# A change to a kernel

A Trainium2 kernel in raw Bass. Each change is traced through the code before it is run; then its result is given, and at the end why.

## The inputs

From the reference program:

~~~python
kernel_name = 'mk_prb_d1_jaxref_r8_603534'
_drawn_inputs = setup_inputs
def setup_inputs(seed: int=0):
    np.random.seed(seed)
    _w = jnp.asarray
    def _L0_attn_setup():
        import jax, jax.numpy as jnp
        import numpy as np
        N_HEAD = 16
        MIN_CTX = 32
        FULL_CTX = 128
        def _pruning_ratio(T):
            if T < MIN_CTX:
                return 1.0
            if T >= FULL_CTX:
                return 0.2
            progress = (T - MIN_CTX) / (FULL_CTX - MIN_CTX)
            return 0.5 - 0.3 * progress
        key = jax.random.key(seed)
        ks = jax.random.split(key, 3)
        B, T, C = (2, 256, 128)
        x = jax.random.normal(ks[0], (B, T, C), jnp.float32)
        w_attn = jax.random.normal(ks[1], (3 * C, C), jnp.float32) * 0.02
        b_attn = jnp.zeros((3 * C,), jnp.float32)
        w_proj = jax.random.normal(ks[2], (C, C), jnp.float32) * 0.02
        b_proj = jnp.zeros((C,), jnp.float32)
        return {'x': x, 'w_attn': w_attn, 'b_attn': b_attn, 'w_proj': w_proj, 'b_proj': b_proj}
    _L0_attn_in = _L0_attn_setup()
    def _L0_ffn_setup():
        import jax, jax.numpy as jnp
        import numpy as np
        B, S, D_MODEL, D_FF, E, R, TOP_K = (4, 256, 128, 512, 8, 16, 2)
        key = jax.random.key(seed)
        ks = jax.random.split(key, 9)
        sd = 1.0 / np.sqrt(D_MODEL)
        return {'hidden_states': jax.random.normal(ks[0], (B, S, D_MODEL), jnp.float32), 'wi': jax.random.normal(ks[1], (D_FF, D_MODEL), jnp.float32) * sd, 'bi': jax.random.normal(ks[2], (D_FF,), jnp.float32) * 0.01, 'wo': jax.random.normal(ks[3], (D_MODEL, D_FF), jnp.float32) * (1.0 / np.sqrt(D_FF)), 'bo': jax.random.normal(ks[4], (D_MODEL,), jnp.float32) * 0.01, 'lora_A': jax.random.normal(ks[5], (E, R, D_MODEL), jnp.float32) * sd, 'lora_B': jax.random.normal(ks[6], (E, D_FF, R), jnp.float32) * 0.02, 'gate_w': jax.random.normal(ks[7], (E, D_MODEL), jnp.float32) * sd, 'gate_b': jax.random.normal(ks[8], (E,), jnp.float32) * 0.01}
    _L0_ffn_in = _L0_ffn_setup()
    _d = {'L0_attn_x': _L0_attn_in['x'], 'L0_attn_w_attn': _L0_attn_in['w_attn'], 'L0_attn_b_attn': _L0_attn_in['b_attn'], 'L0_attn_w_proj': _L0_attn_in['w_proj'], 'L0_attn_b_proj': _L0_attn_in['b_proj'], 'L0_ffn_wi': _L0_ffn_in['wi'], 'L0_ffn_bi': _L0_ffn_in['bi'], 'L0_ffn_wo': _L0_ffn_in['wo'], 'L0_ffn_bo': _L0_ffn_in['bo'], 'L0_ffn_lora_A': _L0_ffn_in['lora_A'], 'L0_ffn_lora_B': _L0_ffn_in['lora_B'], 'L0_ffn_gate_w': _L0_ffn_in['gate_w'], 'L0_ffn_gate_b': _L0_ffn_in['gate_b']}
    _x0 = _d['L0_attn_x']
    _d['L0_attn_x'] = jax.random.normal(jax.random.fold_in(jax.random.key(seed), 1), (8, 512, 128), dtype=_x0.dtype)
    del _x0
    return _d
def setup_inputs(seed=0):
    import zlib
    import numpy as np
    out = dict(_drawn_inputs(seed))
    spreads = {'L0_attn_b_attn': (0.0, 0.531), 'L0_attn_b_proj': (0.0, 0.1)}
    factors = {'L0_attn_w_attn': 8.0,
     'L0_attn_w_proj': 3.586,
     'L0_ffn_bi': 8.0,
     'L0_ffn_bo': 6.371,
     'L0_ffn_gate_b': 23.412}
    for name, (base, spread) in spreads.items():
        noise = np.random.default_rng([zlib.crc32(name.encode()), seed]).standard_normal(out[name].shape)
        drawn = base * np.exp(spread * noise) if base else spread * noise
        out[name] = jnp.asarray(drawn.astype(out[name].dtype))
    for name, factor in factors.items():
        out[name] = (out[name] * factor).astype(out[name].dtype)
    return out
~~~

## The kernel

This version passes the check below. Parts that the changes do not touch are left out, as marked.

~~~python
from contextlib import ExitStack
import concourse.bass as bass
from concourse import mybir
F32 = mybir.dt.float32
BF16 = mybir.dt.bfloat16
ALU = mybir.AluOpType
ACT = mybir.ActivationFunctionType
AX = mybir.AxisListType.X
P = 128
B, T, C = 8, 512, 128
XN = 4
STEPS = 4
NH, HD = 16, 8
NA = T // P
HALF = ((0, 1), (2, 3))
FF, NE, R = 512, 8, 16
NF = FF // P
KEEP = max(1, int(T * 0.2)) - 1
SCALE = 1.0 / HD ** 0.5
EPS = 1e-5
BIG = 1.0e30
MARK = -3.0e38
FAST = 2
SLACK = 8 * FAST
HALVINGS = 8
REACH = 1.25
AIM = KEEP - SLACK / 2 + 0.5
PADS = SLACK
ROUNDS = -(-KEEP // 8)
WIDE = PADS + T
VW = HD + 1
OW = 512 // NH
Q_PART = (0, 0, 1, 1, 0, 2)
K_PART = (0, 1, 0, 1, 2, 0)
ROWS = 96
UNITS = [(a, h, 4 // w) for a, w in ((0, 1), (1, 2), (2, 4), (3, 4)) for h in range(0, NH, 4 // w)]
NU = len(UNITS)
LAST = [max(u for u in range(NU) if UNITS[u][0] == a) for a in range(NA)]
HEADS_TO = [sum(x[2] for x in UNITS[:u + 1]) for u in range(NU)]
OFF = [P * a * (a + 1) // 2 for a in range(NA + 1)]
FOFF = [sum(T - P * x for x in range(c)) for c in range(NA + 1)]
NS_RING, NT_RING, NM_RING = 3, 2, 2
NA_RING, NP_RING = 6, 6
LAG_T, LAG_P = 3, 4
OUT_LAG, OT_LAG, YT_LAG = 1, 2, 4
TAIL = 13
QUAD = 4
GROUPS = NH // QUAD
GROUP_OF = [GROUPS * a + h // QUAD for a, h, g in UNITS]
ENDS_GROUP = [u + 1 == NU or GROUP_OF[u + 1] != GROUP_OF[u] for u in range(NU)]
PLACE_OF = {(a, h + j): (u, (a + 1) * j) for u, (a, h, g) in enumerate(UNITS) for j in range(g)}
NG = NA * GROUPS
HIDDEN_AT = (14, 17, 20, 23)
FFN_JOBS = [("z", 1, "act"), ("mask0", 3, "dve"), ("mask1", 4, "dve")] + \
    [(f"h{f}{j}", HIDDEN_AT[f] + j, "act") for f in range(NF) for j in range(2)] + \
    [("down0", 28, "dve"), ("down1", 30, "dve")]
ATT_JOBS = [(f"ot{a}", LAST[a] + LAG_P + OT_LAG, "dve") for a in range(NA)] + \
    [(f"yt{a}", LAST[a] + LAG_P + YT_LAG, "act") for a in range(NA)] + \
    [("proj0", 40, "dve"), ("proj1", LAST[3] + LAG_P + YT_LAG + 2, "dve")]
PREP_AT = {
# ... lines 61 to 68 left out
    "under_narrow": (38, 30), "under_wide": (38, 30), "reach": (38, 31),
    "marks_narrow": (38, 34), "marks_wide": (38, 34),
    "top0_narrow": (39, 35), "top0_wide": (39, 35), "replace0_narrow": (39, 36), "replace0_wide": (39, 37),
    "top1_narrow": (39, 37), "top1_wide": (39, 38), "replace1_narrow": (39, 39), "replace1_wide": (39, 40),
    "flag": (40, 41),
    "mask_0": (40, 42), "mask_1": (40, 45), "mask_2": (40, 48), "mask_3": (40, 50),
}
SECOND_AT = {
    "moments": 23, "root": 23, "norm": 24, "xt": 26, "q": 27, "k": 29, "gate": 30, "route": 31, "choices": 32,
    "share": 34, "rest_q": 28, "second_q": 29, "third_q": 30, "rest_k": 30, "second_k": 31, "third_k": 32,
}
PREP_JOBS = [("xt", "act"), ("q", "act"), ("k", "act"), ("gate", "dve"), ("v", "dve")] + \
    [(f"s{c}", "act") for c in range(NA)] + [(f"f{a}", "dve") for a in range(NA)] + [("flag", "dve")]
EARLY = ("moments", "root", "norm", "xt", "q", "k", "rest_q", "second_q", "third_q", "rest_k", "second_k", "third_k",
         "gate", "route", "choices", "share")
NW = 14
SETUP_JOBS = [("w_attn", 0), ("small", 7), ("rows", 7), ("w_in", 12), ("w_out", 12), ("lora_b", 12)]
class Plan:
    def __init__(self, steps, preps, setup):
        self.setup = setup
        self.late = range(preps)
        self.early = range(0 if setup else 1, preps + 1)
        jobs = [(o, (name, 0), "act") for name, o in SETUP_JOBS] if setup else []
        for k in range(steps):
            jobs += [(NU * k + o, (name, k), who) for name, o, who in FFN_JOBS + ATT_JOBS]
        jobs += [(self.slot(name, n), (name, n), who) for name, who in PREP_JOBS
                 for n in (self.early if name in EARLY else self.late)]
        jobs.sort(key=lambda x: x[0])
        self.at, self.number, self.place, self.reads, self.last = {}, {}, {}, {}, []
        counts = {"act": 0, "dve": 0}
        for i, (t, key, who) in enumerate(jobs):
            self.at.setdefault(t, []).append(key)
            self.number[key] = i
            if key[0][0] == "h" and key[0][2] == "1":
                self.place[key] = self.place[key[0][:2] + "0", key[1]]
                self.last[self.place[key]] = key
            else:
                self.place[key] = len(self.last)
                self.last.append(key)
            counts[who] += 1
            self.reads[key] = (who, counts[who])
    def slot(self, name, n):
        if n not in (self.early if name in EARLY else self.late):
            return None
        if self.setup:
            return PREP_AT[name][0] if n == 0 else SECOND_AT[name]
        return PREP_AT[name][1] + NU * n
def build(nc, x, w_attn, b_attn, w_proj, b_proj, wi, bi, wo, bo, lora_a, lora_b, gate_w, gate_b, out):
    ctx = ExitStack()
    with ctx:
        def sb(name, shape, dt=F32):
            return ctx.enter_context(nc.sbuf_tensor(name, shape, dt))
        def sem(name):
            return ctx.enter_context(nc.semaphore(name))
# ... lines 123 to 219 left out
        def bank(name):
            return ctx.enter_context(nc.psum_tensor(name, [P, 512], F32))
# ... lines 222 to 225 left out
        names = ["w_in", "x_in", "const", "w_prep", "scored", "masked", "shifted", "turned", "weighed",
                 "summed", "taken", "m_full", "act_read", "dve_read", "varred", "rooted", "xn_done",
                 "limited", "ruled", "centred", "split", "stacked", "less_done", "exp_done",
                 "hot_wide", "scanned", "nf_done", "halved", "counted", "rested", "parted", "again",
                 "selected", "mask_done", "h_sum", "stored", "dve_chain", "pool_chain",
                 "act_chain", "sel", "zeroed", "zeroed_1", "w_first", "w_rows"]
        s = {n: sem(n) for n in names}
        w_in, x_in, const, w_prep = s["w_in"], s["x_in"], s["const"], s["w_prep"]
        scored, masked, shifted, turned = s["scored"], s["masked"], s["shifted"], s["turned"]
        weighed, summed, taken = s["weighed"], s["summed"], s["taken"]
        m_full, act_read, dve_read = s["m_full"], s["act_read"], s["dve_read"]
        varred, rooted, xn_done, split, stacked = s["varred"], s["rooted"], s["xn_done"], s["split"], s["stacked"]
        less_done, exp_done, hot_wide = s["less_done"], s["exp_done"], s["hot_wide"]
        scanned, nf_done, selected, mask_done = s["scanned"], s["nf_done"], s["selected"], s["mask_done"]
        h_sum, stored = s["h_sum"], s["stored"]
        dve_chain, pool_chain, act_chain, sel = s["dve_chain"], s["pool_chain"], s["act_chain"], s["sel"]
        zeroed, halved, counted, rested, parted = s["zeroed"], s["halved"], s["counted"], s["rested"], s["parted"]
        zeroed_1, w_first, w_rows = s["zeroed_1"], s["w_first"], s["w_rows"]
        again, limited, ruled, centred = s["again"], s["limited"], s["ruled"], s["centred"]
        x_d = x.rearrange("b (a p) c -> b p a c", p=P)
        out_d = out.rearrange("b (a p) c -> b p a c", p=P)
        def run_block(i, steps, preps, setup=False):
            plan = Plan(steps, preps, setup)
            into = (lambda n: n % 2) if setup else (lambda n: (n + 1) % 2)
            x_into = (lambda n: n % XN) if setup else (lambda n: (n + 1) % XN)
            at = plan.slot
            nth = (lambda n: n) if setup else (lambda n: n - 1)
            end = NU * max(steps, 1) + TAIL
            def full(name, k):
                return plan.number[name, k] + 1
            def wait_full(eng, name, k):
                eng.wait_ge(m_full, full(name, k))
            def wait_read(eng, name, k):
                who, n = plan.reads[name, k]
                eng.wait_ge(act_read if who == "act" else dve_read, n)
            def groups_to(u):
                return NG * (u // NU) + GROUP_OF[u % NU] + 1
            def m_bank(name, k):
                return ps_m[plan.place[name, k] % NM_RING]
            with nc.Block() as block:
                def store(sp, k, part):
                    wait_read(sp, ("proj0", "proj1")[part], k)
                    lo, hi = ((0, NA - 1), (NA - 1, NA))[part]
                    b = i * STEPS + k
                    sp.dma_start(out_d[bass.ds(b, 1), :, lo:hi, :].rearrange("o p a c -> p (o a) c"),
                                 res[:, lo:hi, :]).then_inc(stored, 16)
                @block.sync
                def _(sp):
                    if setup:
                        sp.dma_start(xs[:, 0, :, :], x_d[0]).then_inc(x_in, 16)
                        sp.dma_start(raw_attn, w_attn.rearrange("(t p) c -> p t c", p=P)).then_inc(w_first, 16)
                        sp.dma_start(raw_bqk[:, :], b_attn[0:2 * P].rearrange("(t p) -> t p", p=P)).then_inc(w_first, 16)
                        sp.dma_start(raw_wi, wi.rearrange("(f p) c -> p f c", p=P)).then_inc(w_in, 16)
                        sp.dma_start(raw_wo, wo).then_inc(w_in, 16)
                        for f in range(NF):
                            sp.dma_start(raw_b[:, f], lora_b[:, P * f:P * f + P, :].rearrange("e p r -> p e r"))\
                                .then_inc(w_in, 16)
                        sp.dma_start(raw_a, lora_a.rearrange("e r c -> (e r) c")).then_inc(w_in, 16)
                        sp.dma_start(raw_wp, w_proj).then_inc(w_in, 16)
                        sp.dma_start(raw_gate[:, :], gate_w).then_inc(w_in, 16)
                        sp.dma_start(raw_bi[:, :], bi.rearrange("(f p) -> f p", p=P)).then_inc(w_in, 16)
                        sp.dma_start(bias_row[:, 0:P], b_attn[2 * P:3 * P].rearrange("(o p) -> o p", o=1))\
                            .then_inc(w_in, 16)
                        sp.dma_start(bias_row[:, P:P + NE], gate_b.rearrange("(o p) -> o p", o=1)).then_inc(w_in, 16)
                        sp.dma_start(bias2[:, 0, :], b_proj.rearrange("(o p) -> o p", o=1)).then_inc(w_in, 16)
                        sp.dma_start(bias2[:, 1, :], bo.rearrange("(o p) -> o p", o=1)).then_inc(w_in, 16)
                    def fetch(n):
                        if nth(n) >= 1:
                            sp.wait_ge(x_in, 16 * nth(n))
                        if n >= XN - 1:
                            wait_read(sp, "down1", n - (XN - 1))
                        if setup:
                            b = n
                        elif n + 1 < STEPS:
                            b = i * STEPS + (n + 1)
                        else:
                            b = (n + 1 - STEPS) + (B - STEPS) - i * (B - STEPS)
                        sp.dma_start(xs[:, x_into(n), :, :],
                                     x_d[bass.ds(b, 1)].rearrange("o p a c -> p (o a) c")).then_inc(x_in, 16)
                    def make_stacks(n):
                        if not setup:
                            sp.wait_ge(scored, NU * n)
                        for t in range(2):
                            if setup:
                                sp.wait_ge((zeroed, zeroed_1)[n], 2)
                            sp.wait_ge(split, 2 * nth(n) + t + 1)
                            stack, part = ((qs, Q_PART), (ks, K_PART))[t]
                            for j in range(len(part)):
                                sp.dma_start(stack[8 * j:8 * j + 8, into(n), :, :], parts[:, t, part[j], :])\
                                    .then_inc(stacked, 16)
                    fetch(1)
                    if setup:
                        make_stacks(0)
                        sp.wait_ge(w_prep, 3)
                        for j in range(2):
                            sp.dma_start(bias_rows[0:3, j, :, :], bias_part[:, j, :, :, :]).then_inc(w_rows, 16)
                        sp.wait_ge(w_rows, 32)
                    for k in range(steps):
                        if k >= 1:
                            make_stacks(k)
                            store(sp, k - 1, 1)
                        if k + 2 <= preps:
                            fetch(k + 2)
                        store(sp, k, 0)
                    make_stacks(preps)
                    if steps:
                        store(sp, steps - 1, 1)
                        sp.wait_ge(stored, 32 * steps)
                    sp.wait_ge(stacked, 192 * len(plan.early))
                @block.gpsimd
                def _(pool):
                    chain = [0]
                    def link(ins):
                        chain[0] += 1
                        ins.then_inc(pool_chain, 1)
                        pool.wait_ge(pool_chain, chain[0])
                    if setup:
                        link(nc.gpsimd.memset(ident[:, :], 0.0))
                        nc.gpsimd.affine_select(out=ident[:, :], in_=ident[:, :], compare_op=ALU.not_equal, fill=1.0,
                                                base=0, pattern=[[-1, P]], channel_multiplier=1).then_inc(const, 1)
                        link(nc.gpsimd.memset(minus_half[:, :], -0.5))
                        link(nc.gpsimd.memset(half_mark[:, :], -MARK / 2))
                        link(nc.gpsimd.memset(not_first[:, :], 1.0))
                        link(nc.gpsimd.affine_select(out=not_first[:, 0:1], in_=not_first[:, 0:1],
                                                     compare_op=ALU.is_gt, fill=0.0, base=0, pattern=[[0, 1]],
                                                     channel_multiplier=1))
# ... lines 352 to 357 left out
                        link(nc.gpsimd.iota(query[:, :], pattern=[[P, NA]], base=1, channel_multiplier=1,
                                            allow_small_or_imprecise_dtypes=True))
                        link(nc.gpsimd.iota(pad_no[:, :, :], pattern=[[0, NA], [1, PADS]], base=0, channel_multiplier=0,
                                            allow_small_or_imprecise_dtypes=True))
                        nc.gpsimd.memset(va[:, :, :, :], 1.0).then_inc(const, 1)
                    def pool_prepares(n, t):
                        if setup and n == 0 and t == at("third_k", 0) + 1:
                            for stack in (qs, ks):
                                nc.gpsimd.memset(stack[:, 1].rearrange("p h t -> p (h t)").bitcast(F32), 0.0)\
                                    .then_inc(zeroed_1, 1)
                        if t == at("root", n):
                            pool.wait_ge(varred, nth(n) + 1)
                            if setup:
                                pool.wait_ge(pool_chain, chain[0])
                            nc.gpsimd.tensor_tensor(rstd[:, :], var[:, :], minus_half[:, :], ALU.pow).then_inc(rooted, 1)
                            pool.wait_ge(rooted, nth(n) + 1)
                            nc.gpsimd.tensor_tensor(shift[:, :], minus_mean[:, :], rstd[:, :], ALU.mult).then_inc(centred, 1)
                        for j in range(2):
                            if t == at(("rest_q", "rest_k")[j], n):
                                wait_read(pool, ("q", "k")[j], n)
                                if n >= 1 and not setup:
                                    wait_full(pool, f"h{NF - 1}1", n - 1)
                                nc.gpsimd.tensor_tensor(rest[:, j, :], qk32[:, j, :], parts[:, j, 0, :], ALU.subtract)\
                                    .then_inc(rested, 1)
                            if t == at(("third_q", "third_k")[j], n):
                                pool.wait_ge(parted, 2 * nth(n) + j + 1)
                                nc.gpsimd.tensor_tensor(parts[:, j, 2, :], rest[:, j, :], parts[:, j, 1, :],
                                                        ALU.subtract).then_inc(split, 1)
                        for a in range(NA):
                            if t == at(f"s{a}", n):
# ... lines 388 to 399 left out
                            link(nc.gpsimd.affine_select(out=edge, in_=edge, compare_op=ALU.not_equal, fill=0.0,
                                                         base=0, pattern=[[-1, P]], channel_multiplier=1))
                            if not setup:
                                pool.wait_ge(masked, NH * NA * n)
                            nc.gpsimd.tensor_tensor(mask[:, into(n), OFF[a]:OFF[a + 1]], nf[:, OFF[a]:OFF[a + 1]],
                                                    work[:, a, PADS:PADS + P * (a + 1)], ALU.subtract)\
                                .then_inc(mask_done, 1)
                    for t in range(end):
                        k, o = divmod(t, NU)
                        if k < steps:
                            a, h0, g = UNITS[o]
                            w = P * (a + 1)
                            for j in range(g):
                                col = ar[:, t % NA_RING, w * j:w * j + w]
                                pool.wait_ge(masked, NH * NA * k + HEADS_TO[o] - g + j + 1)
                                nc.gpsimd.tensor_scalar(col, col, -1.0, mx[:, t % NA_RING, j:j + 1], ALU.mult, ALU.add)\
                                    .then_inc(shifted, 1)
                        for n in range(preps + 1):
                            pool_prepares(n, t)
                        if k < steps:
                            for f in range(NF):
                                if o == dict((n, q) for n, q, _ in FFN_JOBS)[f"h{f}1"] + 1:
# ... lines 422 to 427 left out
                def _(act):
                    chain = [0]
                    def link(ins):
                        chain[0] += 1
                        ins.then_inc(act_chain, 1)
                    def copy(dst, src, name, k, last=True, **kw):
                        ins = nc.scalar.activation(dst, src, ACT.Identity, **kw)
                        ins.then_inc(act_read if last else act_chain, 1)
                    def weights(name):
                        m = m_bank(name, 0)
                        if name == "w_attn":
                            copy(wq[:, :].rearrange("c (d h) -> c d h", d=HD),
                                 m[:, 0:128].rearrange("c (h d) -> c d h", d=HD), name, 0, False)
                            copy(wk[:, :].rearrange("c (d h) -> c d h", d=HD),
                                 m[:, 128:256].rearrange("c (h d) -> c d h", d=HD), name, 0, False)
                            copy(wv[:, :], m[:, 256:384], name, 0, False)
                            copy(bqk_col[:, 0:1], m[:, 384:385], name, 0, False, scale=SCALE)
                            copy(bqk_col[:, 1:2], m[:, 385:386], name, 0)
                        elif name == "w_in":
# ... lines 447 to 451 left out
                        elif name == "small":
                            copy(a_t[:, :], m[:, 0:128], name, 0, False)
                            copy(wp_t[:, :], m[:, 128:256], name, 0, False)
                            copy(gate_t[:, :], m[:, 256:264], name, 0, False)
                            copy(bi_col[:, :], m[:, 264:268], name, 0)
                        elif name == "rows":
                            copy(bias_b[:, :], m[:, 0:P + NE], name, 0)
                    def act_prepares(n, t):
# ... lines 460 to 466 left out
                        if t == at("choices", n):
                            act.wait_ge(less_done, nth(n) + 1)
                            nc.scalar.activation(expd[:, :, :], less[:, :, :], ACT.Exp).then_inc(exp_done, 1)
                            if n >= 1 and not setup:
                                wait_full(act, "mask1", n - 1)
                            for j in range(2):
# ... lines 473 to 480 left out
                        for a in range(NA):
                            if t == at(f"mask_{a}", n):
                                act.wait_ge(selected, n + 1)
                                data = work[:, a, PADS:PADS + P * (a + 1)]
                                nc.scalar.activation(data, data, ACT.Relu, bias=half_mark[:, :])\
                                    .then_inc(limited, 1)
                        r, odd = divmod(t - at("search", n), 2) if n in plan.late else (-1, 0)
                        if 0 <= r < HALVINGS and not odd:
                            act.wait_ge(halved, (HALVINGS + 1) * n + r + 1)
# ... lines 490 to 495 left out
                    for t in range(end):
                        k, o = divmod(t, NU)
                        for name, n in plan.at.get(t, []):
                            if plan.reads[name, n][0] != "act":
                                continue
                            wait_full(act, name, n)
# ... lines 502 to 504 left out
                            elif name == "xt":
                                if n >= 1 and not setup:
                                    wait_full(act, f"h{NF - 1}1", n - 1)
                                copy(xnt[:, into(n), :], m[:, :], name, n)
                            elif name in ("q", "k"):
                                j = ("q", "k").index(name)
                                if nth(n) >= 1:
                                    act.wait_ge(split, 2 * nth(n))
                                    act.wait_ge(stacked, 192 * nth(n))
                                if setup:
                                    wait_read(act, "w_attn", 0)
                                copy(qk32[:, j, :], m[:, :], name, n, False, bias=bqk_col[:, j:j + 1],
                                     scale=(SCALE, 1.0)[j])
                                copy(parts[:, j, 0, :], m[:, :], name, n, bias=bqk_col[:, j:j + 1],
                                     scale=(SCALE, 1.0)[j])
                            elif name[0] == "s":
                                j = int(name[1])
                                if n >= 1:
                                    act.wait_ge(scanned, NA * (n - 1) + j + 1)
                                if setup:
                                    act.wait_ge(const, 2)
                                w = T - P * j
                                nc.scalar.activation(s0[:, FOFF[j]:FOFF[j] + w], m[:, 0:w], ACT.Relu,
                                                     scale=not_first[:, min(j, 1):min(j, 1) + 1]).then_inc(act_read, 1)
                            elif name == "z":
                                if n >= 1:
# ... lines 531 to 543 left out
                        u = t - LAG_T
                        if 0 <= u < NU * steps:
                            a, h0, g = UNITS[u % NU]
                            act.wait_ge(turned, u + 1)
# ... lines 548 to 550 left out
                            nc.scalar.activation(pr[:, u % NP_RING, 0:w], ps_t[u % NT_RING][:, 0:w], ACT.Exp, scale=-1.0)\
                                .then_inc(weighed, 1)
                        for kk in range(steps):
                            for a in range(NA):
                                if t == NU * kk + LAST[a] + LAG_P + OUT_LAG:
# ... lines 556 to 558 left out
                                    nc.scalar.activation(out_t[:, :], ps_o[:, :], ACT.Identity).then_inc(taken, 1)
                        for n in range(preps + 1):
                            act_prepares(n, t)
                @block.tensor
                def _(pe):
                    def fill(name, n):
                        i_place = plan.place[name, n]
                        if i_place >= NM_RING:
                            wait_read(pe, *plan.last[i_place - NM_RING])
                        m = m_bank(name, n)
                        c = into(n)
# ... lines 570 to 592 left out
                        elif name == "rows":
                            pe.wait_ge(w_prep, 2)
                            last = nc.tensor.matmul(m[:, 0:P + NE], ones[0:1, 0:P], bias_row[:, :], start=True, stop=True)
                        elif name == "xt":
                            pe.wait_ge(xn_done, NA * (nth(n) + 1))
                            for a in range(NA):
                                last = nc.tensor.transpose(m[:, P * a:P * a + P], xn[:, a, :], ident[:, :])
                        elif name in ("q", "k"):
                            wait_read(pe, "xt", n)
                            last = nc.tensor.matmul(m[:, :], (wq if name == "q" else wk)[:, :], xnt[:, c, :],
                                                    start=True, stop=True)
                        elif name == "v":
# ... lines 605 to 673 left out
                    def score(u):
# ... lines 675 to 682 left out
                        for j in range(g):
                            last = nc.tensor.matmul(ps_s[u % NS_RING][:, w * j:w * j + w], qs[:, k % 2, h0 + j, P * a:P * a + P],
                                                    ks[:, k % 2, h0 + j, 0:w], start=True, stop=True)
                        last.then_inc(scored, 1)
                    def turn(u):
                        k, o = divmod(u, NU)
                        a, h0, g = UNITS[o]
                        pe.wait_ge(shifted, NH * NA * k + HEADS_TO[o])
                        if u >= NT_RING:
                            pe.wait_ge(weighed, u - NT_RING + 1)
                        for j in range(g * (a + 1)):
                            last = nc.tensor.transpose(ps_t[u % NT_RING][:, P * j:P * j + P],
                                                       ar[:, u % NA_RING, P * j:P * j + P], ident[:, :])
                        last.then_inc(turned, 1)
# ... lines 697 to 713 left out
                    for t in range(end):
                        for name, n in plan.at.get(t, []):
                            fill(name, n)
                        if t < NU * steps:
                            score(t)
                        if 0 <= t - LAG_T < NU * steps:
                            turn(t - LAG_T)
                        if 0 <= t - LAG_P < NU * steps and ENDS_GROUP[(t - LAG_P) % NU]:
                            weigh(t - LAG_P)
                @block.vector
                def _(dve):
                    chain = [0]
                    def link(ins):
                        chain[0] += 1
                        ins.then_inc(dve_chain, 1)
                        dve.wait_ge(dve_chain, chain[0])
                    def constants():
# ... lines 731 to 748 left out
                        link(nc.vector.reciprocal(reach[:, :], query[:, :]))
                        link(nc.vector.tensor_scalar(reach[:, :], reach[:, :], REACH * KEEP, 1.0, ALU.mult, ALU.min))
                        link(nc.vector.tensor_scalar(all_low[:, :], query[:, :], KEEP + 0.5, None, ALU.is_lt))
                        for a in range(NA):
                            w = P * (a + 1)
                            link(nc.vector.memset(few[:, a:a + 1], float(w - AIM if a < 2 else w - 2 * AIM)))
                    def moments(n):
                        c = into(n)
# ... lines 757 to 770 left out
                    def wide(col):
                        return col.rearrange("p (a o) -> p a o", o=1).to_broadcast([P, NA, NE])
                    def choose(j):
                        link(nc.vector.tensor_reduce(best[:, j, :], logit[:, :, :], AX, ALU.max))
                        link(nc.vector.tensor_tensor(eq[:, :, :], logit[:, :, :], wide(best[:, j, :]), ALU.is_equal))
                        link(nc.vector.tensor_tensor(tie[:, :, :], eq[:, :, :], rank[:, :, :], ALU.mult))
                        link(nc.vector.tensor_reduce(best[:, 2 + j, :], tie[:, :, :], AX, ALU.max))
                        ins = nc.vector.tensor_tensor(hot[:, j], tie[:, :, :], wide(best[:, 2 + j, :]), ALU.is_equal)
                        return ins
                    def route(n):
                        wait_full(dve, "gate", n)
                        if setup:
                            wait_read(dve, "rows", 0)
                        if nth(n) >= 1:
                            dve.wait_ge(hot_wide, 2 * nth(n))
                        m = m_bank("gate", n)
                        nc.vector.tensor_tensor(
                            logit[:, :, :], m[:, 0:NA * NE].rearrange("p (a e) -> p a e", e=NE),
                            bias_b[:, P:P + NE].rearrange("p (o e) -> p o e", o=1).to_broadcast([P, NA, NE]), ALU.add)\
                            .then_inc(dve_read, 1)
                        dve.wait_ge(dve_read, plan.reads["gate", n][1])
                        link(choose(0))
                    def route_second(n):
                        link(nc.vector.tensor_tensor(less[:, :, 0:NE], logit[:, :, :], wide(best[:, 0, :]), ALU.subtract))
                        link(nc.vector.tensor_scalar(eq[:, :, :], hot[:, 0], -BIG, None, ALU.mult))
                        link(nc.vector.tensor_tensor(logit[:, :, :], logit[:, :, :], eq[:, :, :], ALU.add))
                        link(choose(1))
                        link(nc.vector.tensor_tensor(hot[:, 1], hot[:, 1], hot[:, 0], ALU.subtract))
                        nc.vector.tensor_tensor(less[:, :, NE:NE + 1].rearrange("p a o -> p (a o)"), best[:, 1, :],
                                                best[:, 0, :], ALU.subtract).then_inc(less_done, 1)
                    def share(n):
                        dve.wait_ge(exp_done, nth(n) + 1)
                        link(nc.vector.tensor_reduce(den[:, :], expd[:, :, 0:NE], AX, ALU.add))
                        link(nc.vector.reciprocal(den[:, :], den[:, :]))
                        c = into(n)
                        link(nc.vector.tensor_scalar(vsum[:, c, :], expd[:, :, NE:NE + 1].rearrange("p a o -> p (a o)"),
                                                     1.0, None, ALU.add))
                        link(nc.vector.tensor_tensor(vsum[:, c, :], vsum[:, c, :], den[:, :], ALU.mult))
                    def forget(n, j):
                        if j == 0 and n >= 1:
                            wait_full(dve, f"f{NA - 1}", n - 1)
                        w = T - P * j
                        link(nc.vector.memset(ft[:, FOFF[j]:FOFF[j] + 1], 0.0))
                        dve.wait_ge(ruled, NA * n + j + 1)
                        nc.vector.tensor_tensor_scan(ft[:, FOFF[j] + 1:FOFF[j] + w], ones[:, 0:w - 1],
                                                     s0[:, FOFF[j]:FOFF[j] + w - 1], 0.0, ALU.mult, ALU.add)\
                            .then_inc(scanned, 1)
                    def search_start(n):
                        dve.wait_ge(dve_read, plan.reads[f"f{NA - 1}", n][1])
                        link(nc.vector.tensor_tensor(step_to[:, :], greatest[:, :], reach[:, :], ALU.mult))
                        for r in range(HALVINGS):
                            chain[0] += 1
                            nc.vector.tensor_scalar(halves[:, r, :], step_to[:, :], 0.5 ** (r + 1), None, ALU.mult)\
                                .then_inc(dve_chain, 1)
                        dve.wait_ge(dve_chain, chain[0])
                        nc.vector.tensor_copy(cut[:, :], halves[:, 0, :]).then_inc(halved, 1)
                    def search_count(n, r):
                        dve.wait_ge(halved, (HALVINGS + 1) * n + r + 1)
                        if r == 0:
                            dve.wait_ge(nf_done, NA * (n + 1))
                            if n >= 1:
                                dve.wait_ge(mask_done, NA * n)
                        for a in (0, 1):
                            w = P * (a + 1)
                            chain[0] += 1
                            nc.vector.tensor_scalar(work[:, a, PADS:PADS + w], nf[:, OFF[a]:OFF[a + 1]], cut[:, a:a + 1],
                                                    None, ALU.is_lt, ALU.add, accum_out=above[:, a:a + 1])\
                                .then_inc(dve_chain, 1)
                    def search_step(n, r):
                        dve.wait_ge(dve_chain, chain[0])
                        dve.wait_ge(counted, 2 * HALVINGS * n + 2 * (r + 1))
                        link(nc.vector.tensor_tensor(step_to[:, :], above[:, :], few[:, :], ALU.is_ge))
                        link(nc.vector.scalar_tensor_tensor(out=step_to[:, :], in0=step_to[:, :], scalar=-0.5,
                                                            in1=halves[:, r, :], op0=ALU.add, op1=ALU.mult))
                        nc.vector.tensor_tensor(cut[:, :], cut[:, :], step_to[:, :], ALU.add).then_inc(halved, 1)
                    def under_threshold(n, tiles):
                        if 0 in tiles:
                            dve.wait_ge(halved, (HALVINGS + 1) * (n + 1))
                            link(nc.vector.scalar_tensor_tensor(out=cut[:, :], in0=all_low[:, :], scalar=-BIG / 10,
                                                                in1=cut[:, :], op0=ALU.mult, op1=ALU.add))
                        for a in tiles:
                            chain[0] += 1
                            nc.vector.tensor_scalar(work[:, a, PADS:PADS + P * (a + 1)], nf[:, OFF[a]:OFF[a + 1]],
                                                    cut[:, a:a + 1], None, ALU.is_ge, ALU.add,
                                                    accum_out=count[:, a:a + 1]).then_inc(dve_chain, 1)
                    def in_reach():
                        dve.wait_ge(dve_chain, chain[0])
                        link(nc.vector.tensor_scalar(bad[:, 0, :], count[:, :], KEEP + 0.5, None, ALU.is_gt))
                        link(nc.vector.scalar_tensor_tensor(out=bad[:, 1, :], in0=all_low[:, :], scalar=1000.0,
                                                            in1=count[:, :], op0=ALU.mult, op1=ALU.add))
                        link(nc.vector.tensor_scalar(bad[:, 1, :], bad[:, 1, :], KEEP - SLACK - 0.5, None, ALU.is_lt))
                        nc.vector.tensor_tensor(bad[:, 0, :], bad[:, 0, :], bad[:, 1, :], ALU.add).then_inc(sel, 1)
                        link(nc.vector.tensor_scalar(count[:, :], count[:, :], SLACK - KEEP, None, ALU.add))
                        link(nc.vector.tensor_tensor(pads01[:, :, :], pad_no[:, :, :],
                                                     count[:, :].rearrange("p (a o) -> p a o", o=1)
                                                     .to_broadcast([P, NA, PADS]), ALU.is_lt))
                        link(nc.vector.tensor_scalar(work[:, :, 0:PADS], pads01[:, :, :], 3.1e38, MARK, ALU.mult, ALU.add))
                    def marks(tiles):
                        for a in tiles:
                            chain[0] += 1
                            data = work[:, a, PADS:PADS + P * (a + 1)]
                            nc.vector.scalar_tensor_tensor(out=data, in0=data, scalar=MARK, in1=nf[:, OFF[a]:OFF[a + 1]],
                                                           op0=ALU.mult, op1=ALU.add).then_inc(dve_chain, 1)
                        dve.wait_ge(dve_chain, chain[0])
                    def eight_largest(tiles):
                        dve.wait_ge(dve_chain, chain[0])
                        for a in tiles:
                            chain[0] += 1
                            nc.vector.max(top8[:, a, :], work[:, a, 0:PADS + P * (a + 1)]).then_inc(dve_chain, 1)
                    def replace_largest(tiles):
                        dve.wait_ge(dve_chain, chain[0])
                        for a in tiles:
                            chain[0] += 1
                            row = work[:, a, 0:PADS + P * (a + 1)]
                            nc.vector.match_replace(row, top8[:, a, :], row, MARK).then_inc(dve_chain, 1)
                    def rounds_from_scratch(n):
                        wait_full(dve, "flag", n)
                        nc.vector.tensor_reduce(flag[:, :], m_bank("flag", n)[0:1, 0:NA], AX, ALU.add).then_inc(dve_read, 1)
                        dve.wait_ge(dve_read, plan.reads["flag", n][1])
                        dve.wait_ge(dve_chain, chain[0])
                        link(nc.vector.tensor_copy(flag_i[:, :], flag[:, :]))
                        failed = dve.value_load(flag_i[0:1, 0:1])
                        with dve.If(failed > 0):
                            dve.sem_clear(again)
                            nc.vector.memset(work[:, :, 0:PADS], MARK).then_inc(again, 1)
# ... lines 896 to 900 left out
                            dve.wait_ge(again, 2 + NA)
                            with dve.Fori(0, ROUNDS):
                                dve.sem_clear(again)
                                for a in range(NA):
# ... lines 905 to 910 left out
                        nc.vector.memset(flag[:, :], 0.0).then_inc(selected, 1)
                    if setup:
                        dve.wait_ge(w_first, 32)
                        nc.vector.tensor_copy(bqk_dh[:, :].rearrange("t (d h) -> t d h", d=HD),
                                              raw_bqk[:, :].rearrange("t (h d) -> t d h", d=HD)).then_inc(w_prep, 1)
                    for t in range(end):
                        k, o = divmod(t, NU)
                        for name, n in plan.at.get(t, []):
                            if plan.reads[name, n][0] != "dve":
                                continue
                            m = m_bank(name, n)
                            if name == "v":
                                wait_full(dve, name, n)
                                if setup:
                                    wait_read(dve, "rows", 0)
                                    dve.wait_ge(const, 2)
# ... lines 927 to 931 left out
                                        m[:, P * a:P * a + P].rearrange("p (h d) -> p h d", d=HD),
                                        bias_b[:, 0:P].rearrange("p (h d) -> p h d", d=HD), ALU.add)
                                ins.then_inc(dve_read, 1)
                            elif name == "gate":
                                route(n)
                            elif name == "flag":
                                rounds_from_scratch(n)
                            elif name[0] == "f":
                                a = int(name[1])
                                wait_full(dve, name, n)
                                if n >= 1 and a == 0:
                                    dve.wait_ge(mask_done, NA * n)
                                nc.vector.tensor_scalar(nf[:, OFF[a]:OFF[a + 1]], m[:, 0:P * (a + 1)], -1.0, None,
                                                        ALU.mult, ALU.min, accum_out=greatest[:, a:a + 1])\
                                    .then_inc(dve_read, 1)
                            elif name[0:4] == "mask":
                                j = int(name[4])
                                wait_full(dve, name, n)
                                wait_read(dve, "z", n)
                                if n >= 1:
                                    wait_full(dve, f"h{NF - 1}1", n - 1)
                                    dve.wait_ge(split, 2 * n)
                                nc.vector.tensor_tensor(zm[:, j, :], m[:, :], z[:, :], ALU.mult).then_inc(dve_read, 1)
                            elif name[0:4] == "down":
                                wait_full(dve, name, n)
                                for a in HALF[int(name[4])]:
                                    ins = nc.vector.scalar_tensor_tensor(
                                        out=down[:, a, :], in0=m[:, P * a:P * a + P], scalar=vsum[:, n % 2, a:a + 1],
                                        in1=xs[:, n % XN, a, :], op0=ALU.mult, op1=ALU.add)
                                ins.then_inc(dve_read, 1)
                            elif name[0:2] == "ot":
                                a = int(name[2])
                                wait_full(dve, name, n)
                                if n >= 1:
                                    wait_full(dve, f"yt{a}", n - 1)
                                o3 = m[:, :].rearrange("p (h d) -> p h d", d=OW)
                                link(nc.vector.reciprocal(rec[:, :].rearrange("p (h o) -> p h o", o=1),
                                                          o3[:, :, HD:VW]))
                                nc.vector.tensor_tensor(
                                    y[:, a, :, :], o3[:, :, 0:HD],
                                    rec[:, :].rearrange("p (h o) -> p h o", o=1).to_broadcast([P, NH, HD]), ALU.mult)\
                                    .then_inc(dve_read, 1)
                            elif name[0:4] == "proj":
# ... lines 975 to 979 left out
                                nc.vector.tensor_tensor(res[:, lo:hi, :].rearrange("p a c -> p (a c)"),
                                                        m[:, 0:P * (hi - lo)],
                                                        down[:, lo:hi, :].rearrange("p a c -> p (a c)"), ALU.add)\
                                    .then_inc(dve_read, 1)
                        if k < steps:
                            a, h0, g = UNITS[o]
                            w = P * (a + 1)
# ... lines 987 to 991 left out
                            for j in range(g):
                                nc.vector.tensor_tensor_reduce(
                                    out=ar[:, t % NA_RING, w * j:w * j + w], in0=ps_s[t % NS_RING][:, w * j:w * j + w],
                                    in1=mask[:, k % 2, OFF[a]:OFF[a + 1]], scale=1.0, scalar=MARK, op0=ALU.add, op1=ALU.max,
                                    accum_out=mx[:, t % NA_RING, j:j + 1]).then_inc(masked, 1)
                        for n in range(preps + 1):
                            if t == at("moments", n):
                                moments(n)
                                if setup and n == 0:
                                    constants()
                            if t == at("route", n):
# ... lines 1003 to 1005 left out
                            for c in range(NA):
                                if t == at(f"scan{c}", n):
                                    forget(n, c)
                            if n not in plan.late:
                                continue
                            if t == at("search", n) - 1:
                                search_start(n)
                            r, odd = divmod(t - at("search", n), 2)
                            if 0 <= r < HALVINGS:
                                (search_step if odd else search_count)(n, r)
                            for width, tiles in (("narrow", (0, 1, 2)), ("wide", (3,))):
                                if t == at(f"under_{width}", n):
                                    under_threshold(n, tiles)
                            if t == at("reach", n):
                                in_reach()
                            for width, tiles in (("narrow", (0, 1, 2)), ("wide", (3,))):
                                if t == at(f"marks_{width}", n):
                                    marks(tiles)
                            for r in range(FAST):
                                for width, tiles in (("narrow", (0, 1)), ("wide", (2, 3))):
                                    if t == at(f"top{r}_{width}", n):
                                        eight_largest(tiles)
                                for width, tiles in (("narrow", (0, 1, 2)), ("wide", (3,))):
                                    if t == at(f"replace{r}_{width}", n):
                                        replace_largest(tiles)
            with nc.Block() as clear:
                @clear.sync
                def _(sp):
                    for one in s.values():
                        sp.sem_clear(one)
        run_block(0, 0, 1, setup=True)
        with nc.Fori(0, B // STEPS) as i:
            run_block(i, STEPS, STEPS)
_INS = ['L0_attn_x', 'L0_attn_w_attn', 'L0_attn_b_attn', 'L0_attn_w_proj', 'L0_attn_b_proj', 'L0_ffn_wi', 'L0_ffn_bi',
        'L0_ffn_wo', 'L0_ffn_bo', 'L0_ffn_lora_A', 'L0_ffn_lora_B', 'L0_ffn_gate_w', 'L0_ffn_gate_b']
def kernel(**inputs):
    import numpy as _np
    import concourse.bacc as _bacc
    from concourse import mybir as _mybir
    from concourse.bass_utils import run_bass_kernel_spmd as _run
    nc = _bacc.Bacc("TRN2", target_bir_lowering=False, num_devices=1)
    arrays, args = {}, []
    for name in _INS:
        a = _np.ascontiguousarray(inputs[name])
        arrays[f"in_{name}"] = a
        args.append(nc.dram_tensor(f"in_{name}", a.shape, _mybir.dt.from_np(a.dtype), kind="ExternalInput").ap())
    out = nc.dram_tensor("out", (8, 512, 128), _mybir.dt.float32, kind="ExternalOutput").ap()
    build(nc, *args, out)
    r = _run(nc, [arrays], core_ids=[0])
    return r.results[0]["out"]
~~~

## The check

Each version is built for the chip and then run in the instruction-level simulator with its race detector on. The run must end, and the outputs must be finite and agree with the reference within bounds. A version can fail by a data race, a semaphore race, a deadlock, NaN or inf, wrong values, a read of memory that it has not written, or a refusal by the build. The simulator fills memory that was never written with NaN and refuses most reads of bytes that still belong to an earlier tile.

## Change 1, to the kernel above

~~~diff
--- before.py
+++ after.py
@@ -9,7 +9,7 @@
 P = 128
 B, T, C = 8, 512, 128
 XN = 4
-STEPS = 4
+STEPS = B
 NH, HD = 16, 8
 NA = T // P
 HALF = ((0, 1), (2, 3))
@@ -87,7 +87,7 @@
     def __init__(self, steps, preps, setup):
         self.setup = setup
         self.late = range(preps)
-        self.early = range(0 if setup else 1, preps + 1)
+        self.early = range(0, preps + 1) if setup else range(1, preps)
         jobs = [(o, (name, 0), "act") for name, o in SETUP_JOBS] if setup else []
         for k in range(steps):
             jobs += [(NU * k + o, (name, k), who) for name, o, who in FFN_JOBS + ATT_JOBS]
@@ -244,7 +244,7 @@
         again, limited, ruled, centred = s["again"], s["limited"], s["ruled"], s["centred"]
         x_d = x.rearrange("b (a p) c -> b p a c", p=P)
         out_d = out.rearrange("b (a p) c -> b p a c", p=P)
-        def run_block(i, steps, preps, setup=False):
+        def run_block(steps, preps, setup=False):
             plan = Plan(steps, preps, setup)
             into = (lambda n: n % 2) if setup else (lambda n: (n + 1) % 2)
             x_into = (lambda n: n % XN) if setup else (lambda n: (n + 1) % XN)
@@ -266,7 +266,7 @@
                 def store(sp, k, part):
                     wait_read(sp, ("proj0", "proj1")[part], k)
                     lo, hi = ((0, NA - 1), (NA - 1, NA))[part]
-                    b = i * STEPS + k
+                    b = k
                     sp.dma_start(out_d[bass.ds(b, 1), :, lo:hi, :].rearrange("o p a c -> p (o a) c"),
                                  res[:, lo:hi, :]).then_inc(stored, 16)
                 @block.sync
@@ -296,10 +296,8 @@
                             wait_read(sp, "down1", n - (XN - 1))
                         if setup:
                             b = n
-                        elif n + 1 < STEPS:
-                            b = i * STEPS + (n + 1)
                         else:
-                            b = (n + 1 - STEPS) + (B - STEPS) - i * (B - STEPS)
+                            b = n + 1
                         sp.dma_start(xs[:, x_into(n), :, :],
                                      x_d[bass.ds(b, 1)].rearrange("o p a c -> p (o a) c")).then_inc(x_in, 16)
                     def make_stacks(n):
@@ -321,13 +319,15 @@
                             sp.dma_start(bias_rows[0:3, j, :, :], bias_part[:, j, :, :, :]).then_inc(w_rows, 16)
                         sp.wait_ge(w_rows, 32)
                     for k in range(steps):
+                        if k in plan.early:
+                            make_stacks(k)
                         if k >= 1:
-                            make_stacks(k)
                             store(sp, k - 1, 1)
-                        if k + 2 <= preps:
+                        if k + 2 < preps:
                             fetch(k + 2)
                         store(sp, k, 0)
-                    make_stacks(preps)
+                    if setup:
+                        make_stacks(preps)
                     if steps:
                         store(sp, steps - 1, 1)
                         sp.wait_ge(stored, 32 * steps)
@@ -1033,9 +1033,8 @@
                 def _(sp):
                     for one in s.values():
                         sp.sem_clear(one)
-        run_block(0, 0, 1, setup=True)
-        with nc.Fori(0, B // STEPS) as i:
-            run_block(i, STEPS, STEPS)
+        run_block(0, 1, setup=True)
+        run_block(STEPS, STEPS - 1)
 _INS = ['L0_attn_x', 'L0_attn_w_attn', 'L0_attn_b_attn', 'L0_attn_w_proj', 'L0_attn_b_proj', 'L0_ffn_wi', 'L0_ffn_bi',
         'L0_ffn_wo', 'L0_ffn_bo', 'L0_ffn_lora_A', 'L0_ffn_lora_B', 'L0_ffn_gate_w', 'L0_ffn_gate_b']
 def kernel(**inputs):
~~~

### Trace

1. Hunks in order.
   - `STEPS = B`: 8 steps in one block. It touches the loop counts and every per-block semaphore total.
   - `Plan.early`: in the main block it goes from `range(1, preps + 1)` to `range(1, preps)`. It touches the job list, the places in the `ps_m` ring and `len(plan.early)`.
   - `run_block` signature: `i` is dropped.
   - `store`: `b = k` for the row of `out_d`.
   - `fetch`: `b = n + 1` for the row of `x_d`, with `xs` slot `x_into(n)`.
   - Sync loop: `make_stacks(k)` only where `k in plan.early`; `fetch(k + 2)` only if `k + 2 < preps`; the trailing `make_stacks(preps)` only in setup. It touches `qs`, `ks`, `stacked`, `x_in`.
   - Calls: setup is `run_block(0, 1, setup=True)`, main is `run_block(8, 7)`. The `Fori` is gone.

2. Plan values. Setup has steps 0, preps 1, late {0}, early {0, 1}, the same as before. Main has late {0..6} and early {1..6}. In main `into(n)` is (n+1)%2, so preparation n serves image n+1. Late 0..6 gives images 1..7. Early 1..6 gives images 2..7. Setup leaves image 0 complete and the early part of image 1. All eight images are covered.

3. Input loads. Setup loads image 0 by its first DMA and image 1 by `fetch(1)`, into `xs` slots 0 and 1. Main calls `fetch(1)` for image 2 in slot 2, then at k = 0..4 calls fetch 2..6, for images 3..7 in slots 3, 0, 1, 2, 3. At k = 5, k + 2 = 7 is not below 7, so it stops, with no row 8 read. Does slot 0 still hold image 0 when image 4 arrives? `wait_read(sp, "down1", n - (XN - 1))` at n = 3 waits for `down1` of step 0, the reader of `xs[:, 0]`. At n = 6 it waits for `down1` of step 3, whose slot is 3, the slot being filled. That closes it. The `x_in` waits at n >= 2 are 16(n-1), one load at a time.

4. Output rows: k = 0..7, parts 0 and 1, so sixteen stores and `stored` = 256. The final wait is `32 * steps` = 256. It agrees.

5. Stacks. Each `make_stacks` issues 6 + 6 DMAs, so 12 x 16 = 192. Main calls it at k = 1..6, giving 1152, and the last wait is 192 x 6 = 1152. At n = 1 it waits `scored` >= 44 (NU = 4 + 8 + 16 + 16 = 44) and `split` >= 1, then 2. At n = 6 it waits `scored` >= 264 and `split` >= 11, then 12. Six early preparations can supply these. At k = 7 no stack is made and only `store(6, 1)` comes. Closed.

6. Absent slots. Loops run `for n in range(preps + 1)`, so n = 7 occurs in main with neither early nor late. `at(...)` then returns None, and `t == None` is false. The lines doing arithmetic on `at("search", n)` in the vector block stand after `if n not in plan.late: continue`. The scalar one carries `if n in plan.late else (-1, 0)`. Parts of `pool_prepares` and `act_prepares` are left out, so they are not judged here.

7. Which waits count early preparations by the step number rather than by the preparation number? The early set is now smaller than the set of steps. The semaphores raised by early work include `split`, `stacked`, `varred`, `rooted`, `centred`, `rested`, `less_done` and `exp_done`. Most printed waits use `nth(n)` with n from the preparation, at most 6, so `nth` is at most 5. Those are within the supply.

8. One wait does not. In the vector job branch for `mask`:
   `if n >= 1: wait_full(dve, f"h{NF - 1}1", n - 1)` and `dve.wait_ge(split, 2 * n)`.
   This job is `("mask0", 3, "dve")` or `("mask1", 4, "dve")` of `FFN_JOBS`. It is added `for k in range(steps)`, so here n is the step, from 0 to 7.

9. The supply of `split`. The printed increment is the pool's `third_q` / `third_k`: `nc.gpsimd.tensor_tensor(parts[:, j, 2, :], ...).then_inc(split, 1)`, for j = 0, 1, at `at("third_q", n)` and `at("third_k", n)`. `third_q` and `third_k` are in `EARLY`, so in main they exist for n = 1..6. That gives two per preparation and 12 in total. Could a hidden line add more? The printed waits `2 * nth(n) + t + 1` in `make_stacks` and `2 * nth(n)` before the `q` copy fix the scale at exactly two per preparation.

10. Does a leftover from setup help? Setup raises `split` to 4 with early {0, 1}, but each `run_block` ends with the `clear` block, which does `sp.sem_clear(one)` for every semaphore. Main starts from 0.

11. Hand run of the wait.
   - Step 1: needs 2, supplied by preparation 1.
   - Step 3: needs 6, supplied by 1..3.
   - Step 6: needs 12, supplied by 1..6.
   - Step 7, t = 308 + 3 = 311: needs 14, and the counter stops at 12.
   In the old main block the steps were 0..3 with early 1..4, so the largest demand was 6 against a supply of 8. The change drops the preparation belonging to the last step, and this wait still asks for it.

12. What follows. The vector queue is in order, so it stays at `split >= 14` before the `zm[:, 0, :]` product. Every later masked score, `ot`, `proj0` and `down` of step 7 is behind it. The pool waits for `masked`, the tensor engine for reads of `ps_m`, and sync for `wait_read` of `proj0` at k = 7. No remaining instruction raises `split`.

13. Is something met earlier? Mask writes use `(n + 1) % 2` after `masked` >= 64n, so image n-1 has been consumed by then, also past the old boundary at step 4. The step-7 jobs merely take consecutive ring places, and `fill` waits on the reader of two places before. `mask_3` of n = 6 falls at 264 + 50 = 314, inside `end` = 352 + 13. No space or operand changes. Nothing printed fails before t = 311.

14. Weighing. Image coverage, loads, stores and stack counts all close. The unmet `split` wait in step 7 is certain on every schedule, since it compares 14 with a final count of 12. The forecast is a hang in the vector queue at `mask0` of the last step, found by the simulator.

Verdict before the run: it deadlocks (chance of passing: 3 in 100).

### Result

The version deadlocked.

~~~text
DeadlockException: Deadlock detected!
simulate(): machine quiescent with 13 timeline(s) still parked — deadlock:
  The program has branches, so an instruction said to be still to come may never run.
  Core 0: DVE is stuck at I-13209 (TensorTensor, kernel.py:954): split (Sem120) is 12 and must be >= 14. Everything found on this core that adds to it has run; PL I-2127 (TensorTensor, kernel.py:384) is the last in program order.
  Core 0: ACT is stuck at I-4200 (EventSemaphore, just before kernel.py:551): turned (Sem107) is 310 and must be >= 311. PE I-9336 (Matmult, kernel.py:694) would add 1, but comes 11 instructions after I-9323, where PE is stuck; 41 more instructions would add to it.
  Core 0: SP is stuck at I-1026 (DMA
~~~

## Trying a fix

Steps 8, 9 and 11 found it: DVE's `split` (Sem120) at 12 against 14 is `dve.wait_ge(split, 2 * n)` at step 7. ACT's `turned` wait is only downstream; SP's line is cut. The repair caps the count at the supply of `plan.early`, keeping all six preparations awaited.

~~~diff
--- before.py
+++ after.py
@@ -951,5 +951,5 @@
                                 if n >= 1:
                                     wait_full(dve, f"h{NF - 1}1", n - 1)
-                                    dve.wait_ge(split, 2 * n)
+                                    dve.wait_ge(split, 2 * min(n, len(plan.early)))
                                 nc.vector.tensor_tensor(zm[:, j, :], m[:, :], z[:, :], ALU.mult).then_inc(dve_read, 1)
                             elif name[0:4] == "down":
~~~

With `len(plan.early)` equal to 6, steps 1 to 6 wait for 2 to 12 as before, and step 7 waits for 12, the final count. Nothing raises `split` afterwards, so no splitting work can overlap the last `zm` writes. The remaining risk is a left-out wait later in step 7, such as one in a hidden-layer or projection branch, that also counts a missing preparation. The printed ones close, so a pass is likely. Chance of passing: 87 in 100.

The patched version passed the check.

The pass confirms that 12 satisfies step 7's wait and that no left-out wait of that step asks for a missing preparation; the patched version was not run on a chip. The patch cures the fault. It adds no order at step 7, since the same queue already waited for 12 at step 6, and gives up neither an overlap nor part of the change. No other printed wait needs the same cap.

## Why change 1 failed

A wait at step `n` for `2 * n` on `split`, which each early preparation of the block raises twice, can be met only if the block has at least `n` such preparations. This rests on the code's arithmetic. Before the change, the main block prepared one image more than its last step's wait counted, which hid the dependence. The Trainium skill's page "Debugging Trainium Hangs" lists unsatisfiable semaphore waits as a cause of hangs, so a chip would hang too (not run).

The trace in hindsight. Step 11 decided it, with steps 8 to 10 fixing the wait, the two increments per preparation and the clear. Step 12 is false on where sync stops. At k = 7 sync first runs `store(6, 1)`, whose `wait_read` is on `proj1` of step 6. That is a vector job at t = 264 + 43 + 4 + 4 + 2 = 317, behind the wait at t = 311, so sync parks there before it reaches `proj0` at k = 7. The jobs behind the wait thus include some of step 6, such as `ot3` at t = 313. Step 5 also leaves out `store(7, 0)`, which the loop issues at k = 7. Neither slip changes the verdict. The result settles that no left-out line adds to `split` beyond step 9's total. Step 6 left unjudged the hidden parts of `pool_prepares` and `act_prepares` for n = 7; the patched version's pass shows no failure there in the simulator. What the `split` wait protects, likely memory shared by `zm` and the splitting buffers, rests on left-out lines.

To carry over. When a change alters the number of steps or of preparations in a block, recount every semaphore raised per preparation against each wait whose threshold is computed from the step number, at the last step.
